# A change to a kernel

A Trainium2 kernel in raw Bass. Each change is traced through the code before it is run; then its result is given, and at the end why.

## The inputs

From the reference program:

~~~python
kernel_name = 'mk_seq_postln_d2_jaxref_r8_29ec37'
~~~

The reference program's inputs, by name, type and shape:

~~~text
L0_attn_resid_pre: float32 [8, 256, 128]
L0_attn_W_Q: float32 [16, 128, 64]
L0_attn_b_Q: float32 [16, 64]
L0_attn_W_K: float32 [16, 128, 64]
L0_attn_b_K: float32 [16, 64]
L0_attn_W_V: float32 [16, 128, 64]
L0_attn_b_V: float32 [16, 64]
L0_attn_W_O: float32 [16, 64, 128]
L0_attn_b_O: float32 [128]
L0_attn_ln1_w: float32 [128]
L0_attn_ln1_b: float32 [128]
L0_attn_ln2_w: float32 [128]
L0_attn_ln2_b: float32 [128]
L0_ffn_Wr: float32 [128, 16]
L0_ffn_br: float32 [16]
L0_ffn_W1: float32 [16, 128, 256]
L0_ffn_b1: float32 [16, 256]
L0_ffn_W2: float32 [16, 256, 128]
L0_ffn_b2: float32 [16, 128]
L1_attn_W1: float32 [1, 128]
L1_attn_b1: float32 [128]
L1_attn_W2: float32 [256, 128]
L1_ffn_wqkv: float32 [2, 128, 1536]
L1_ffn_q_scale: float32 [2, 64]
L1_ffn_k_scale: float32 [2, 64]
L1_ffn_wo: float32 [2, 512, 128]
L1_ffn_ln_g: float32 [2, 128]
L1_ffn_ln_b: float32 [2, 128]
L1_ffn_w1: float32 [2, 128, 682]
L1_ffn_b1: float32 [2, 682]
L1_ffn_w2: float32 [2, 341, 128]
L1_ffn_b2: float32 [2, 128]
~~~

## The kernel

This version passes the check below. Parts that the changes do not touch are left out, as marked.

~~~python
import concourse.bass as bass
from concourse import mybir
from contextlib import ExitStack
F32 = mybir.dt.float32
BF16 = mybir.dt.bfloat16
I32 = mybir.dt.int32
ALU = mybir.AluOpType
ACT = mybir.ActivationFunctionType
AX = mybir.AxisListType
P = 128
D = 128
B, S = 8, 256
TB = S // P
NT = B * TB
CH = 4
NC = NT // CH
EPS = 1e-5
H0, DH = 16, 64
# ... lines 19 to 21 left out
NE, HE = 16, 256
# ... lines 23 to 27 left out
TURN_BANKS, UP_BANKS, DOWN_BANKS = (0, 1, 6), (2, 3), (4, 5, 7)
WROW = HE + KE
LAYERS, H1, WIN = 2, 8, 64
INNER = H1 * DH
PAIRS1 = H1 // 2
# ... lines 33 to 42 left out
def build_program(nc, A, out):
    with ExitStack() as ctx:
        def sb(name, shape, dt=F32):
            return ctx.enter_context(nc.sbuf_tensor(name, shape, dt))
        def sem(name):
            return ctx.enter_context(nc.semaphore(name))
# ... lines 49 to 51 left out
        ident = sb("ident", [P, P])
# ... lines 53 to 83 left out
        qks = sb("qks", [P, 2, LAYERS, DH])
        rot = sb("rot", [P, LAYERS, 4, TB, DH])
        stream = sb("stream", [P, 3 * NT, D])
# ... lines 87 to 90 left out
        big = sb("big", [P, SLOTS * S])
# ... lines 92 to 99 left out
        def carve(which, dims, dt=F32):
# ... lines 101 to 109 left out
        def from_scratch(*dims):
            return carve(1, dims)
        xT = sb("xT", [P, NT * P])
# ... lines 113 to 116 left out
        rstd = sb("rstd", [P, 4, CH])
        x_in = [sem(f"x_in{c}") for c in range(NC)]
        w_in = sem("w_in")
        rows_zero = sem("rows_zero")
        rows_in = [sem(f"rows_in{i}") for i in range(2)]
        qkv_in, wo_in, bias_in = sem("qkv_in"), sem("wo_in"), sem("bias_in")
        const_ready = sem("const_ready")
        vec_ps = sem("vec_ps")
        vec_ready = sem("vec_ready")
        VEC_TURNED = 1
        bo_ps = sem("bo_ps")
        phase_done = sem("phase_done")
        xt_done = sem("xt_done")
        START_BANKS = (4, 5, 7, 4)
        def apart(eng):
            eng.wait_ge(const_ready, 1)
# ... lines 133 to 139 left out
        rows_var, rows_rstd, a_xn, a_tr = (sem(n) for n in ("rows_var", "rows_rstd", "a_xn", "a_tr"))
        xn = x3
        bv_wide = acc[:, 0:PAIRS0, :]
        bv_ready = sem("bv_ready")
        bo_ready = sem("bo_ready")
# ... lines 145 to 156 left out
        outside_dve, outside_pe = sem("outside_dve"), sem("outside_pe")
        XSUM, VDIAG, VOUT, TURNED = 1, 2, 3, 4
        VTOT, VPROJ, TURN = 1, 2, 3
        nb = [from_scratch(4) for i in range(2)]
# ... lines 161 to 163 left out
        d_fill = sem("d_fill")
        xd = nc.dram_tensor("routed_in", (NE * EROWS, D), F32, kind="Internal").ap()
        xd_fill = xd.rearrange("(g p r) d -> p g (r d)", g=SLOTS, p=P)
        staged = [sem(f"b_staged{i}") for i in range(4)]
        (b_zero, b_qk, b_qksb, b_v, b_vsb, b_s, b_nb, b_e, b_r, b_p, b_t0, b_t1, b_pt0, b_pt1, b_z, b_zsb) = (
            sem(f"b_{n}") for n in ("zero", "qk", "qksb", "v", "vsb", "s", "nb", "e", "r", "p", "t0", "t1",
# ... lines 170 to 174 left out
        def later(count):
            return not isinstance(count, int) or count > 0
# ... lines 177 to 200 left out
        (c_x0, c_o, c_mid, c_u, c_var, c_rstd, c_x1, c_xtps, c_xt, c_lg, c_sub, c_exp,
         c_acc) = (sem(f"c_{n}") for n in (
# ... lines 203 to 239 left out
        x_tile = [sem(f"x_tile{i}") for i in range(XB)]
        o_tile = [sem(f"o_tile{i}") for i in range(3)]
# ... lines 242 to 250 left out
        (d_w1s, d_tiles, d_w, d_b1, d_route, d_rank, d_sent, d_tr, d_xT, d_up, d_g, d_down, d_out) = (
            sem(f"d_{n}") for n in ("w1s", "tiles", "w", "b1", "route", "rank", "sent", "tr", "xT", "up", "g", "down", "out"))
        got_in = [sem(f"got{b}") for b in range(6)]
        at[0] = 0
        def two(make, *dims):
            return [make(*dims) for _ in range(2)]
        rn = two(from_big, TB)
        nrm = two(from_big, TB, D)
        xnT = [from_big(2 * S) for _ in range(4)]
        rel = two(from_big, TB * S)
        zb = two(from_big, S)
        az = two(from_big, S)
        sp = two(from_big, S)
        x2_at = at[0]
        x2 = [from_big(TB, D) for _ in range(B)]
        OUT0_BANK = 1
        (e_var, e_rstd, e_nrm, e_xnps, e_xn, e_sim, e_rel, e_ctr, e_log, e_sp,
         e_o, e_y, e_yvar, e_yrstd) = (sem(f"e_{n}") for n in (
             "var", "rstd", "nrm", "xnps", "xn", "sim", "rel", "ctr", "log",
             "sp", "o", "y", "yvar", "yrstd"))
        def batch_live(b):
            return 0 <= b < B
        def run_batches(batch, last):
            for b in range(-2, last + 1):
                batch(b)
        at[0], at[1] = 0, 0
        qkT1 = two(from_big, 2, PAIRS1, S)
        at[0] = x2_at
        v1_odd = from_big(TB, INNER)
        vmid = two(from_big, INNER)
        sq1 = two(from_big, INNER)
        t1 = two(from_big, INNER)
        t2 = two(from_big, INNER)
        assert at[0] <= GOT_AT
        at[0] = GOT_AT
        qk_first = from_big(2 * INNER)
# ... lines 287 to 302 stand in the diff
        h2T = from_scratch(S)
# ... lines 304 to 317 stand in the diff
            return not isinstance(m, int) or 0 <= m < UNITS
        QK_BANK = (4, 6, 3, 5)
        V_BANK = (4, 5)
        TURN_QK = ((4, 2), (6, 7))
        SCORES = ((0, 1), (2, 3), (0, 1), (2, 3))
        TURN_P = ((7, 6), (1, 0))
        Z_BANK = (7, 5)
        OUT_BANK, SHIFT_BANK, NORMED_BANK, FFN_BANK = 5, 2, 4, 6
        HIDDEN = ((1, 0), (3, 7))
        RANK = (1, 0, 3, 2)
        def x_bank(m):
            return bank((3, 4)[m] if m < 2 else 1)
        def scores_both(a):
            lo, hi = SCORES[a]
            return psum[:, lo:hi + 1, 0:S]
# ... lines 333 to 336 left out
        def rotated(m, i):
            return f_rot, m * 4 + i + 1, m
        def projected_v(m, t):
            return f_v[t], m + 1, m
        def turned(m, half_):
            return f_trs, m * 4 + 2 * half_ + 2, m
        def scored(m, a):
            return f_e, m * 4 + RANK[a] + 1, m
        def turned_p(m, half_, r):
            return (f_pt0, f_pt1)[r], m * 2 + half_ + 1, m
        def summed(m, half_):
            return f_zsb, m * 2 + half_ + 1, m
# ... lines 349 to 354 left out
        ENDS_AFTER = {UNITS - 1: (0,), UNITS: (1,), UNITS + 1: (2,), UNITS + 2: (3,), UNITS + 3: (4,)}
        def turned_probs(half_, r):
            return bank(TURN_P[half_][r]).rearrange("p (b n) -> p b n", n=DH)
        def turned_probs_half(half_, r):
            return pt1[half_].rearrange("p a h t n -> p (a h t) n")[:, :, r * DH:(r + 1) * DH]
        spare = w_qkv0[:, :, :].rearrange("p a n -> p (a n)")
        wqkv1s = (wqkv1[:, :], spare[:, 0:3 * INNER])
# ... lines 362 to 387 left out
        out_sem = sem("out_sem")
# ... lines 389 to 391 left out
        def _(sp_):
# ... lines 393 to 401 left out
            for j, name in enumerate("QKV"):
                for h in range(2):
                    o = j * P + h * DH
                    sp_.dma_start(w_qkv0[:, :, o:o + DH],
                                  A[f"L0_attn_W_{name}"].rearrange("(a two) d k -> two d a k", two=2)[h]).then_inc(qkv_in, 16)
# ... lines 407 to 413 left out
            def stage(b, a, g, s):
# ... lines 415 to 418 left out
                sp_.dma_start(xst[s][:], xT[:, bass.ds(b * S, S)]).then_inc(staged[s], 16)
                fill(g)
            def fill(g):
                sp_.dma_start(xd_fill[:, bass.ds(g, 1), :].rearrange("p a n -> p (a n)"), zfill[:]).then_inc(d_fill, 16)
# ... lines 423 to 425 left out
            def rows(r, n, src, w=P):
                sp_.dma_start(vrows[1][r:r + n, 0:w], src).then_inc(rows_in[1], 16)
# ... lines 428 to 435 left out
            def load(dst, src):
                sp_.dma_start(dst, src).then_inc(w_in, 16)
# ... lines 438 to 446 left out
            for j, name in enumerate(("q", "k")):
                load(qks[:, j], A[f"L1_ffn_{name}_scale"].rearrange("a b -> (a b)").partition_broadcast(P)
                     .rearrange("p (a b) -> p a b", a=LAYERS))
            layer1_load(load, 0, ("qk", "v", "o", "f1", "f2"))
            for g in range(4):
                fill(g)
            with sp_.Fori(1, B) as b:
                with sp_.Fori(0, PAIRS0 // 4) as pp:
                    for r in range(4):
                        stage(b, pp * 4 + r, b * PAIRS0 + pp * 4 + r, r)
# ... lines 457 to 465 left out
            layer1_load(second, 1, ("qk", "v", "o", "f1", "f2"))
            sp_.wait_ge(layer_in, 7 * 16)
            for ready in (f_wqk, f_wv, f_wwo, f_wf1, f_wf2):
                sp_.sem_inc(ready, UNITS)
# ... lines 470 to 472 left out
            def fetch(j):
# ... lines 474 to 476 left out
                sp_.dma_start(xtile[j % XB], xd[bass.ds(row, P), :]).then_inc(x_tile[j % XB], 16)
            def put(j, n):
                sp_.wait_ge(d_out, j + n)
                sp_.dma_start(od[j * P:(j + n) * P, :].rearrange("(t p) d -> p t d", p=P),
                              otile[:, j % 6:j % 6 + n, :]).then_inc(o_tile[j // 2 % 3], 16)
            for j in range(TILES + XB):
                if j < TILES:
                    fetch(j)
# ... lines 485 to 490 stand in the diff
                sp_.dma_start(outc[:, o:o + n, :], x5[:, o:o + n, :]).then_inc(out_sem, 16)
            sp_.wait_ge(out_sem, 16 * len(ENDS))
        @block.gpsimd
        def _(pool):
            def row_rstd(c):
                pool.wait_ge(rows_var, c + 1)
                pool.tensor_tensor(rstd[:, c, :], ve[:, c, :], mhalf[:, 0:CH], ALU.pow).then_inc(rows_rstd, 1)
            pool.memset(ident[:], 0.0)
# ... lines 499 to 502 left out
            pool.affine_select(out=ident[:], in_=ident[:], compare_op=ALU.not_equal, fill=1.0, base=0,
# ... lines 504 to 516 left out
            pool.affine_select(out=batch_rows[:], in_=batch_rows[:], compare_op=ALU.is_ge, fill=0.0, base=0,
                               pattern=[[-H0, B]], channel_multiplier=1)
# ... lines 519 to 522 left out
            pool.affine_select(out=band[:], in_=band[:], compare_op=ALU.is_ge, fill=NEG, base=WIN,
                               pattern=[[0, TB], [1, P]], channel_multiplier=-1)
            pool.affine_select(out=batch_rows[:], in_=batch_rows[:], compare_op=ALU.is_ge, fill=0.0, base=H0 - 1,
                               pattern=[[H0, B]], channel_multiplier=-1)
# ... lines 527 to 530 left out
            pool.memset(band[0:WIN, 1, WIN:P], 0.0)
            pool.affine_select(out=lower[:], in_=lower[:], compare_op=ALU.is_ge, fill=0.0, base=-1,
                               pattern=[[1, P]], channel_multiplier=-1)
            pool.tensor_copy(identb[:], ident[:])
# ... lines 535 to 551 left out
            def normalise(g, s, t):
# ... lines 553 to 555 left out
                pool.tensor_tensor(y, y, rs[s][:, t, :].unsqueeze(2).to_broadcast([P, 2, n]), ALU.mult).then_inc(b_p, 1)
# ... lines 557 to 576 left out
            def ln_rstd(c, which):
                k = 2 * (c % 2) + which
                pool.tensor_tensor(rstd[:, k, :], ve[:, k, :], mhalf[:, 0:CH], ALU.pow).then_inc(c_rstd, 1)
            def residual(c):
                pool.wait_ge(c_mid, c + 1)
                pool.tensor_tensor(uC[c % 2], mid[c % 2], x0[:, c * CH:(c + 1) * CH, :], ALU.add).then_inc(c_u, 1)
# ... lines 583 to 613 left out
            def first_weights(j):
# ... lines 615 to 617 left out
                pool.tensor_copy(w1s[j % 3], w1all[:, bass.ds(expert, 1), :].rearrange("p a n -> p (a n)")
# ... lines 619 to 627 left out
            def gather(b):
                for t in range(b * TB, (b + 1) * TB):
                    for k in range(2):
                        pool.indirect_dma_start(out=got[k][t], out_offset=None, in_=od,
                                                in_offset=bass.IndirectOffsetOnAxis(ap=backi[:, k, t:t + 1], axis=0)
                                                ).then_inc(got_in[b % 6], 16)
            def norm_rstd(b):
                pool.wait_ge(e_var, b + 1)
                pool.tensor_tensor(rstd[:, b % 2, :], ve[:, b % 2, :], mhalf[:, 0:2 * TB], ALU.pow).then_inc(e_rstd, 1)
            def end_rstd(b):
                pool.wait_ge(e_yvar, b + 1)
                pool.tensor_tensor(rstd[:, 2 + b % 2, 0:TB], ve[:, 2 + b % 2, 0:TB], mhalf[:, 0:TB],
                                   ALU.pow).then_inc(e_yrstd, 1)
            def batch(b):
                if batch_live(b): norm_rstd(b)
# ... lines 643 to 656 stand in the diff
                j, t = 1 - i // 2, i % 2
                if later(m * 2 - 2):
                    pool.wait_ge(f_tr, m * 2 - 2)
                pool.wait_ge(f_rot, m * 4 + i + 1)
                pool.tensor_tensor(qk[m % 2][t][:, j * INNER:(j + 1) * INNER], t1[i % 2], t2[i % 2],
                                   ALU.add).then_inc(f_add, 1)
            def inverse_norm(m, j):
# ... lines 664 to 681 stand in the diff
                pool.wait_ge(f_var, m + 1)
                pool.tensor_tensor(rstd[:, 0, 0:TB], ve[:, 0, 0:TB], mhalf[:, 0:TB], ALU.pow).then_inc(f_rstd, 1)
            def normalise1(m, a):
                if not live(m):
                    return
# ... lines 687 to 719 stand in the diff
                                   ALU.pow).then_inc(rows_rstd, 1)
            def last_rstds():
# ... lines 722 to 736 stand in the diff
        def _(act):
            act.wait_ge(vec_ps, 1)
            act.activation(vec[:, 0:R_B1], bank(6)[:, 0:R_B1], ACT.Copy)
            act.drain()
            act.activation(w_qkv0[:, :, 3 * P], vec[:, R_BQ:R_BQ + PAIRS0], ACT.Copy, scale=DH ** -0.5)
            act.activation(w_qkv0[:, :, 3 * P + 1], vec[:, R_BK:R_BK + PAIRS0], ACT.Copy)
            act.activation(bv_wide, vec[:, R_BV:R_BV + PAIRS0].unsqueeze(2).to_broadcast([P, PAIRS0, P]),
                           ACT.Copy).then_inc(bv_ready, 1)
            act.drain()
            for c in range(NC):
                act.wait_ge(a_tr, c + 1)
                act.activation(xT[:, c * CH * P:(c + 1) * CH * P], bank(START_BANKS[c]), ACT.Identity,
                               scale=vec[:, R_LN1W:R_LN1W + 1], bias=vec[:, R_LN1B:R_LN1B + 1]).then_inc(xt_done, 1)
            def qk_out(g, r):
# ... lines 751 to 753 left out
                if later(g - 1):
                    act.wait_ge(b_s, g - 1)
                act.activation(qT[s][:], bank(6)[:, 0:S], ACT.Identity, bias=w[:, 3 * P:3 * P + 1],
                               scale=DH ** -0.5)
                act.activation(kT[s][:], bank(6)[:, S:2 * S], ACT.Identity,
                               bias=w[:, 3 * P + 1:3 * P + 2]).then_inc(b_qksb, 1)
            def expo(g, s, t):
                act.wait_ge(b_nb, g + 1)
                if later(g - 1):
                    act.wait_ge(b_t1, g - 1)
                for h in range(2):
                    last = act.activation(pr[s][:, t, h, :], scores_of(s)[:, h, t * S:(t + 1) * S], ACT.Exp,
                                          bias=nb[s][:, 2 * t + h:2 * t + h + 1],
                                          accum_out=sm[s][:, 2 * t + h:2 * t + h + 1])
                last.then_inc(b_e, 1)
            def probs_out(g):
                act.wait_ge(b_t0, g + 1)
                if later(g):
# ... lines 772 to 784 left out
            def turned_out_x1(c):
                act.wait_ge(c_xtps, c + 1)
                act.activation(xT[:, c * CH * P:(c + 1) * CH * P], bank(4 + c % 2), ACT.Copy).then_inc(c_xt, 1)
            def doubled(c):
                act.wait_ge(c_x1, c + 1)
                act.activation(base[:, c * CH:(c + 1) * CH, :].rearrange("p t d -> p (t d)"),
                               acc[:, c * CH:(c + 1) * CH, :].rearrange("p t d -> p (t d)"), ACT.Copy,
                               scale=2.0).then_inc(c_acc, 1)
# ... lines 793 to 810 left out
            def gelu(j):
# ... lines 812 to 814 left out
                for kt in range(KE):
                    last = act.activation(gE[j % 3][:, kt, :], bank(UP_BANKS[j % 2])[:, kt * P:(kt + 1) * P], ACT.Gelu,
                                          bias=w1s[j % 3][:, HE + kt:HE + kt + 1])
                last.then_inc(d_g, 1)
# ... lines 819 to 833 left out
            def counter_out(b):
# ... lines 835 to 844 left out
                act.activation(a, a, ACT.Ln, bias=onecol[:]).then_inc(e_log, 1)
# ... lines 846 to 849 left out
            def shift_in(m):
# ... lines 851 to 853 left out
                act.wait_ge(f_xT, m + 1)
                if later(m - 2):
                    act.wait_ge(f_vps[0], m - 2)
                act.activation(hT[s][0:64, :], x_bank(m)[0:64, 0:S], ACT.Copy)
                act.activation(hT[s][64:P, 1:S], x_bank(m)[64:P, 0:S - 1], ACT.Copy).then_inc(f_hT, 1)
            def square(m, i):
                if not live(m):
                    return
                act.wait_ge(f_qk, m * 4 + i + 1)
                if later(m * 4 + i - 1):
                    act.wait_ge(f_rot, m * 4 + i - 1)
                act.activation(sq1[i % 2], bank(QK_BANK[i]), ACT.Square).then_inc(f_sq, 1)
            def value_out(m, t):
# ... lines 867 to 869 left out
                if later(m * 2 - 2):
                    act.wait_ge(f_z, m * 2 - 2)
                act.activation(v1[m % 2][:, t, :], bank(V_BANK[t]), ACT.Copy).then_inc(f_v[t], 1)
            def turned_out(m, half_):
                if not live(m):
                    return
                act.wait_ge(f_tr, m * 2 + half_ + 1)
                if later(m * 4 - 4):
                    act.wait_ge(f_s, m * 4 - 4)
                for u in range(2):
                    act.activation(qkT1[m % 2][:, :, 2 * half_:2 * half_ + 2, u * P:(u + 1) * P],
                                   bank(TURN_QK[half_][u]).rearrange("p (j b n) -> p j b n", j=2, b=2),
                                   ACT.Copy).then_inc(f_trs, 1)
            def expo(m, a):
                if not live(m):
                    return
                act.wait_ge(f_nb, m * 4 + RANK[a] + 1)
                if later(m * 2 + a // 2 - 1):
                    act.wait_ge(f_t, m * 2 + a // 2 - 1)
# ... lines 889 to 897 stand in the diff
                    return
                act.wait_ge(f_t, m * 2 + half_ + 1)
                if later(m):
                    act.wait_ge(f_z, m * 2 + half_ - 1)
                act.activation(turned_probs_half(half_, 0), turned_probs(half_, 0), ACT.Copy).then_inc(f_pt0, 1)
            def z_out(m, half_):
                if not live(m):
                    return
                act.wait_ge(f_z, m * 2 + half_ + 1)
                if later(m - 1):
                    act.wait_ge(f_wo, m - 1)
                act.activation(oT1[m % 2][:, 2 * half_:2 * half_ + 2, :].rearrange("p a n -> p (a n)"),
                               bank(Z_BANK[half_]), ACT.Copy).then_inc(f_zsb, 1)
            def normed_out(m):
# ... lines 912 to 915 left out
                if later(m):
                    act.wait_ge(f_a, m)
                act.activation(h2T[:], bank(NORMED_BANK)[:, 0:S], ACT.Identity,
                               scale=lvec(m)[:, 0:1], bias=lvec(m)[:, 1:2]).then_inc(f_h2, 1)
            def gelus(m):
# ... lines 921 to 923 left out
                if later(m):
                    act.wait_ge(f_hg, m)
                for c, (o, w) in enumerate(FCH):
                    last = act.activation(gl[0:w, c, :], hidden_bank(1, c), ACT.Gelu, bias=lvec(m)[0:w, 5 + c:6 + c])
                last.then_inc(f_gl, 1)
# ... lines 929 to 962 left out
        def _(pe):
            pe.wait_ge(const_ready, 1)
            pe.wait_ge(rows_in[0], 16 * N_ROWS[0])
            pe.transpose(bank(6)[:, 0:P], vrows[0][:], ident[:]).then_inc(vec_ps, 1)
# ... lines 967 to 1086 left out
            pe.transpose(bank(4)[:, 0:P], outside[:], ident[:]).then_inc(outside_pe, 1)
# ... lines 1088 to 1099 left out
            pe.transpose(bank(0)[:, 0:P], vrows[1][:], ident[:]).then_inc(vec_ps, 1)
# ... lines 1101 to 1146 left out
            def turn_tile(j):
# ... lines 1148 to 1150 left out
                pe.transpose(bank(TURN_BANKS[j % 3])[:, 0:P], xtile[j % XB], ident[:]).then_inc(d_tr, 1)
# ... lines 1152 to 1179 left out
            def turn0(b):
# ... lines 1181 to 1183 left out
                for t in range(TB):
                    pe.transpose(bank(0)[:, t * P:(t + 1) * P], x2[b][:, t, :], ident[:])
                    mm = pe.transpose(bank(0)[:, S + t * P:S + (t + 1) * P], nrm[b % 2][:, t, :], ident[:])
# ... lines 1187 to 1210 left out
                    mm = pe.matmul(o, sp[b % 2][:, t * P:(t + 1) * P], w2c[:, 1, :], start=False, stop=True)
                mm.then_inc(e_o, 1)
            def batch(b):
                if batch_live(b - 1): counter(b - 1)
                if batch_live(b): similarities(b)
                if batch_live(b - 2): out0(b - 2)
                if batch_live(b + 1): turn0(b + 1)
# ... lines 1218 to 1231 stand in the diff
                    return
                if i == 0:
                    pe.wait_ge(f_wqk, m + 1)
                    pe.wait_ge(f_hT, m + 1)
                    freed(pe, (f_h2, m - 3, m - 4), turned(m - 2, 0), projected_v(m - 3, 0), rotated(m - 1, 0))
                elif i == 1:
                    freed(pe, (f_x, m - 4 + B, m - 5), turned(m - 2, 1), turned_p(m - 3, 0, 1), rotated(m - 1, 1))
                elif i == 2:
                    freed(pe, (f_gl, m - 3, m - 4), scored(m - 2, 3), scored(m - 2, 1), rotated(m - 1, 2))
                else:
                    freed(pe, projected_v(m - 1, 1), (f_xm, m - 2, m - 3), summed(m - 3, 1), rotated(m - 1, 3))
                j, t = 1 - i // 2, i % 2
                pe.matmul(bank(QK_BANK[i]), hT[m % 3][:, t * P:(t + 1) * P], wqkv1s[m // B][:, j * INNER:(j + 1) * INNER],
                          start=True, stop=True).then_inc(f_qk, 1)
            def project_v(m, t):
# ... lines 1247 to 1250 left out
                else:
                    pe.wait_ge(f_wv, m + 1)
                    freed(pe, (f_xm, m - 1, m - 2), summed(m - 2, 1), rotated(m, 3))
                pe.matmul(bank(V_BANK[t]), hT[m % 3][:, t * P:(t + 1) * P], wqkv1s[m // B][:, 2 * INNER:3 * INNER],
                          start=True, stop=True).then_inc(f_vps[t], 1)
            def turn_qk(m, half_):
                if not live(m):
                    return
                if half_ == 0:
# ... lines 1260 to 1266 stand in the diff
                    freed(pe, turned_p(m - 1, 0, 1), rotated(m + 1, 1), rotated(m, 1))
                    freed(pe, turned_p(m - 1, 0, 0), (f_gl, m - 2, m - 3), summed(m - 2, 0), turned(m - 1, 1))
                for j in range(2):
                    for b_ in range(2):
                        for t in range(TB):
                            for r in range(2):
                                rows = slice(r * DH, (r + 1) * DH)
                                o = (j * PAIRS1 + 2 * half_ + b_) * P
                                c = (j * 2 + b_) * P + t * DH
                                mm = pe.transpose(bank(TURN_QK[half_][r])[:, c:c + DH], qk[m % 2][t][rows, o:o + P],
                                                  ident[rows, rows])
                mm.then_inc(f_tr, 1)
            def scores1(m, a):
                if not live(m):
                    return
                pe.wait_ge(f_trs, m * 4 + 2 * (a // 2) + 2)
# ... lines 1283 to 1285 left out
                elif a == 0:
                    freed(pe, turned_p(m - 1, 1, 1), (f_hg, m - 2, m - 3), scored(m - 1, 2))
                    freed(pe, (f_hT, m + 3, m + 2), turned_p(m - 1, 1, 0), (f_hg, m - 2, m - 3), scored(m - 1, 2),
                          (f_hT, m + 2, m + 1), (f_hT, m + 1, m))
# ... lines 1290 to 1292 left out
                for u in range(2):
                    for h in range(2):
                        rows = slice(h * DH, (h + 1) * DH)
                        pe.matmul(bank(SCORES[a][h])[u * WIN:(u + 1) * WIN, 0:S], identb[rows, rows],
                                  (band if u == h else band_swapped)[rows].rearrange("p t n -> p (t n)"),
                                  start=True, stop=False, skip_group_check=True)
                for t in range(TB):
                    for u in range(2):
                        for h in range(2):
# ... lines 1302 to 1304 left out
                            elif t == 1:
                                keys, n = k[:, WIN:3 * WIN], P
                            else:
                                keys, n = k[:, 0:WIN], WIN
                            o = u * P + t * WIN
                            mm = pe.matmul(bank(SCORES[a][h])[u * WIN:(u + 1) * WIN, t * P:t * P + n],
                                           qkT1[s][h * DH:(h + 1) * DH, 0, a, o:o + WIN], keys, start=False, stop=True,
                                           skip_group_check=True)
                mm.then_inc(f_s, 1)
            def turn_probs1(m, half_):
                if not live(m):
                    return
                pe.wait_ge(f_p, m * 2 + half_ + 1)
                pe.wait_ge(f_pp, m * 2 + half_ + 1)
                if half_ == 0:
                    freed(pe, (f_gl, m - 1, m - 2), summed(m - 1, 0), turned(m, 1))
                    freed(pe, rotated(m + 2, 1), (f_x, m - 2 + B, m - 3), turned(m, 1))
                else:
                    freed(pe, (f_hg, m - 1, m - 2), scored(m, 2))
                for a in range(2):
                    for h in range(2):
                        for t in range(TB):
                            for r in range(2):
                                rows = slice(r * DH, (r + 1) * DH)
                                mm = pe.transpose(turned_probs(half_, r)[:, (a * 2 + h) * TB + t, :],
                                                  p1[2 * half_ + a][rows, h, t, :], ident[rows, rows])
                mm.then_inc(f_t, 1)
            def values1(m, half_):
                if not live(m):
                    return
                s = m % 2
                pe.wait_ge(f_pt0, m * 2 + half_ + 1)
                pe.wait_ge(f_pt1, m * 2 + half_ + 1)
# ... lines 1338 to 1344 stand in the diff
                for a in range(2):
                    for v, t, o, n in ((v1[s][:, 0, :], 0, 0, P), (vmid[s], 1, 0, WIN), (v1[s][:, 1, :], 1, WIN, WIN)):
                        for h in range(2):
                            c = a * S + t * P + o
                            d = (2 * (2 * half_ + a) + h) * DH
                            mm = pe.matmul(bank(Z_BANK[half_])[h * DH:(h + 1) * DH, c:c + n], v[:, d:d + DH],
                                           pt1[half_][:, a, h, t, o:o + n], start=True, stop=True, skip_group_check=True)
                mm.then_inc(f_z, 1)
            def attn_out(m):
# ... lines 1354 to 1356 left out
                pe.wait_ge(f_zsb, m * 2 + 2)
                for t in range(TB):
                    for a in range(PAIRS1):
                        mm = pe.matmul(bank(OUT_BANK)[:, t * P:(t + 1) * P], oT1[m % 2][:, a, t * P:(t + 1) * P],
                                       wo1s[m // B][:, a, :], start=(a == 0), stop=(a == PAIRS1 - 1))
                mm.then_inc(f_wo, 1)
            def shift_mid(m):
                if not live(m):
                    return
                pe.wait_ge(f_xm, m + 1)
                freed(pe, scored(m + 1, 3), (f_hn, m, m - 1), scored(m, 3))
                o = shifted()
                pe.matmul(o, shift[:], xm[m % 2][:, :, DH:P], start=True, stop=False, skip_group_check=True)
                pe.matmul(o[:, 1, :], carry[:], xm[m % 2][:, 0, DH:P], start=False, stop=True,
                          skip_group_check=True).then_inc(f_sh, 1)
            def turn_normed(m):
                if not live(m):
                    return
                pe.wait_ge(f_hn, m + 1)
                freed(pe, turned(m + 2, 0), projected_v(m + 1, 0), projected_v(m, 0))
                for t in range(TB):
                    mm = pe.transpose(bank(NORMED_BANK)[:, t * P:(t + 1) * P], hn[:, t, :], ident[:])
# ... lines 1379 to 1450 left out
        def _(dve):
            def ln_stats(src, n, k, ready):
# ... lines 1453 to 1458 left out
                dve.tensor_scalar(ve[:, k, 0:n], mv[:, k, 0:n, 1], EPS, None, ALU.add).then_inc(ready, 1)
            def ln_apply(dst, src, n, k):
                for t in range(n):
                    last = dve.tensor_scalar(dst(t), src(t), mv[:, k, t, 0:1], rstd[:, k, t:t + 1],
# ... lines 1463 to 1480 left out
            dve.tensor_tensor(bo_all[:], bo_all[:], bank(5)[:, 0:D], ALU.add).then_inc(bo_ready, 1)
# ... lines 1482 to 1493 left out
            def z_out(g):
                dve.wait_ge(b_z, g + 1)
                apart(dve)
                dve.tensor_copy(zT[:, g, :], bank(7)[:, S:2 * S]).then_inc(b_zsb, 1)
            def inverse_sums(g, s, t):
                dve.wait_ge(b_e, g * 2 + t + 1)
                if later(g - 1):
                    dve.wait_ge(b_p, g * 2 - 2)
                dve.reciprocal(rs[s][:, t, :], sm[s][:, 2 * t:2 * t + 2]).then_inc(b_r, 1)
            def probs_out(g):
                dve.wait_ge(b_t1, g + 1)
                if later(g):
                    dve.wait_ge(b_z, g)
                dve.tensor_copy(turned_half(1), turned_bank(1)).then_inc(b_pt1, 1)
            def mask_scores(g, s):
                dve.wait_ge(b_s, g + 1)
                diagonal = scores_of(s).rearrange("p h (b n) -> p h b n", n=P)[:, :, 0:4:3, :]
                dve.tensor_tensor(diagonal, diagonal, mask, ALU.mult)
                dve.drain()
            def neg_max(g, s, t):
                if t == 0:
                    dve.tensor_reduce(nb[s][:, 0:2], scores_of(s)[:, :, 0:P + 1], AX.X, ALU.max, negate=True)
                else:
                    dve.tensor_reduce(nb[s][:, 2:4], scores_of(s)[:, :, S:2 * S], AX.X, ALU.max,
                                      negate=True).then_inc(b_nb, 1)
            def v_out(g, r):
                dve.wait_ge(b_v, g + 1)
                if later(g - 3):
                    dve.wait_ge(b_z, g - 3)
                dve.tensor_copy(vS[r][:], bank(7)[:, 0:S].rearrange("p (t n) -> p t n", t=TB)).then_inc(b_vsb, 1)
            def slot(g, r, q):
# ... lines 1525 to 1531 left out
                if slot_live(g + 2): inverse_sums(g + 2, s, 1)
                if isinstance(g, int) and g == -2:
                    dve.wait_ge(outside_pe, VPROJ)
                    dve.tensor_tensor(vout[:], bank(5)[:, 0:D].unsqueeze(1).to_broadcast([P, B, D]),
                                      batch_rows[:].unsqueeze(2).to_broadcast([P, B, D]), ALU.mult).then_inc(outside_dve, 1)
                if slot_live(g + 2): v_out(g + 2, (r + 2) % 4)
            run_slots(dve, slot)
            dve.wait_ge(outside_pe, TURN)
# ... lines 1540 to 1545 stand in the diff
                        dve.tensor_tensor(rot[:, la, 2 * j, t, :], tab[:, 2 * j, t, :], qks[:, j, la, :], ALU.mult)
                        for a, b_ in ((0, 32), (32, 0)):
                            dve.tensor_tensor(rot[:, la, 2 * j + 1, t, a:a + 32], tab[:, 2 * j + 1, t, a:a + 32],
                                              qks[:, j, la, b_:b_ + 32], ALU.mult)
            dve.wait_ge(c_x0, 1)
            def mid_stats(c):
                dve.wait_ge(c_o, c + 1)
                dve.tensor_tensor(mid[c % 2], bank(6 + c % 2).rearrange("p (t d) -> p t d", t=CH),
                                  x3[:, c * CH:(c + 1) * CH, :], ALU.add)
                dve.drain().then_inc(c_mid, 1)
                ln_stats(lambda t: mid[c % 2][:, t, :], CH, 2 * (c % 2), c_var)
                for t in range(CH):
                    dve.scalar_tensor_tensor(acc[:, c * CH + t, :], mid[c % 2][:, t, :], mv[:, 2 * (c % 2), t, 0:1], ln2w[:],
                                             ALU.subtract, ALU.mult)
                dve.drain()
            def post_stats(c):
# ... lines 1562 to 1564 left out
                for t in range(CH):
                    dve.scalar_tensor_tensor(y[:, t, :], y[:, t, :], rstd[:, 2 * (c % 2), t:t + 1], uC[c % 2][:, t, :],
                                             ALU.mult, ALU.add)
# ... lines 1568 to 1573 left out
            def select(c):
                dve.wait_ge(c_lg, c + 1)
                dve.tensor_tensor(chunk(lg, c), bank(2 + c % 2)[:, 0:CH * NE].rearrange("p (t e) -> p t e", t=CH),
                                  br[:].unsqueeze(1).to_broadcast([P, CH, NE]), ALU.add)
# ... lines 1578 to 1697 left out
            def out_tile(j):
# ... lines 1699 to 1701 left out
                dve.tensor_tensor(otile[:, j % 6, :], bank(DOWN_BANKS[j % 3])[:, 0:D], w2s[j % 6][:, KE * D:(KE + 1) * D],
                                  ALU.add).then_inc(d_out, 1)
# ... lines 1704 to 1726 left out
            def norm_stats(b):
# ... lines 1728 to 1735 left out
                dve.tensor_scalar(ve[:, k, 0:TB], mv[:, k, 0:TB, 1], EPS, None, ALU.add).then_inc(e_var, 1)
            def normed(b):
# ... lines 1738 to 1744 left out
                for t in range(TB):
                    last = dve.tensor_scalar(nrm[k][:, t, :], acc[:, b * TB + t, :], mv[:, k, t, 0:1], rn[k][:, t:t + 1],
                                             ALU.subtract, ALU.mult)
                last.then_inc(e_nrm, 1)
            def softplus(b):
# ... lines 1750 to 1752 left out
                dve.scalar_tensor_tensor(sp[b % 2][:], zb[b % 2][:], 0.0, az[b % 2][:], ALU.max, ALU.add).then_inc(e_sp, 1)
            def end_stats(b):
                y = x2[b]
                dve.wait_ge(e_o, b + 1)
                dve.tensor_tensor(y[:], y[:], bank(OUT0_BANK)[:, 0:S].rearrange("p (t d) -> p t d", t=TB), ALU.add)
                dve.drain().then_inc(e_y, 1)
                ln_stats(lambda t: y[:, t, :], TB, 2 + b % 2, e_yvar)
            def end_apply(b):
                dve.wait_ge(e_yrstd, b + 1)
                ln_apply(lambda t: x3[:, b * TB + t, :], lambda t: x2[b][:, t, :], TB, 2 + b % 2).then_inc(f_x, 1)
# ... lines 1763 to 1769 left out
            def fixed_parts():
                for s in range(3):
                    dve.memset(hT[s][64:P, 0:1], 0.0)
# ... lines 1773 to 1775 left out
            def rotate(m, i):
# ... lines 1777 to 1779 left out
                dve.wait_ge(f_sq, m * 4 + i + 1)
                o3 = lambda v: v.rearrange("p (h k) -> p h k", k=DH)
                dve.tensor_reduce(ssx[:, t, j * H1:(j + 1) * H1, 0], o3(sq1[i % 2]), AX.X, ALU.add)
                if later(m * 4 + i - 1):
                    dve.wait_ge(f_add, m * 4 + i - 1)
                src = o3(bank(QK_BANK[i]))
                o1, o2 = o3(t1[i % 2]), o3(t2[i % 2])
# ... lines 1787 to 1818 stand in the diff
                dve.wait_ge(f_e, m * 4 + RANK[a] + 1)
                if a % 2:
                    dve.reciprocal(rs1[a][:], sm1[a][:]).then_inc(f_r, 1)
                    return
                dve.reciprocal(rs1[a][:], sm1[a][:])
                dve.drain()
                dve.tensor_tensor(p1[a], p1[a], rs1[a].unsqueeze(3).to_broadcast([P, 2, TB, P]), ALU.mult).then_inc(f_p, 1)
            def probs_out(m, half_):
                if not live(m):
                    return
                dve.wait_ge(f_t, m * 2 + half_ + 1)
                if later(m):
                    dve.wait_ge(f_z, m * 2 + half_ - 1)
                dve.tensor_copy(turned_probs_half(half_, 1), turned_probs(half_, 1)).then_inc(f_pt1, 1)
            def residual_mid(m):
                if not live(m):
                    return
                dve.wait_ge(f_wo, m + 1)
                dve.tensor_tensor(xm[m % 2][:], stream[:, bass.ds(m * TB, TB), :],
                                  bank(OUT_BANK)[:, 0:S].rearrange("p (t d) -> p t d", t=TB), ALU.add).then_inc(f_xm, 1)
            def residual_out(m):
# ... lines 1840 to 1842 left out
                dve.tensor_tensor(stream[:, bass.ds(m * TB + NT, TB), :], xm[m % 2][:],
                                  bank(FFN_BANK)[:, 0:S].rearrange("p (t d) -> p t d", t=TB), ALU.add).then_inc(f_x, 1)
            def mid_parts(m, t):
                return xm[m % 2][:, t, 0:DH], shifted()[:, t, :]
            def stats_mid(m):
                if not live(m):
                    return
                dve.wait_ge(f_sh, m + 1)
# ... lines 1851 to 1857 left out
                dve.tensor_scalar(ve[:, 0, 0:TB], mv[:, 0, 0:TB, 1], EPS, None, ALU.add).then_inc(f_var, 1)
            def normed_mid(m):
                if not live(m):
                    return
                dve.wait_ge(f_rstd, m + 1)
                if later(m):
                    dve.wait_ge(f_h2ps, m)
                for t in range(TB):
                    for k, part in enumerate(mid_parts(m, t)):
                        last = dve.tensor_scalar(hn[:, t, k * DH:(k + 1) * DH], part, mv[:, 0, t, 0:1], rstd[:, 0, t:t + 1],
                                                 ALU.subtract, ALU.mult)
                last.then_inc(f_hn, 1)
            def gate(m):
# ... lines 1871 to 1874 left out
                if later(m):
                    dve.wait_ge(f_w2, m)
                for c, (o, w) in enumerate(FCH):
                    last = dve.scalar_tensor_tensor(hg[0:w, c, :], hidden_bank(0, c), lvec(m)[0:w, 2 + c:3 + c],
                                                    gl[0:w, c, :], ALU.add, ALU.mult)
                last.then_inc(f_hg, 1)
            def finish(e):
# ... lines 1882 to 1884 left out
                dve.tensor_tensor(y, y, x3[:, o:o + n, :], ALU.add)
# ... lines 1886 to 1892 left out
            def step(n):
                normalise1(n - 2, 0)
                normalise1(n - 2, 3)
                residual_mid(n - 3)
                rotate(n, 1)
                stats_mid(n - 3)
                normalise1(n - 2, 2)
                gate(n - 4)
                normed_mid(n - 3)
                probs_out(n - 2, 0)
# ... lines 1903 to 1909 stand in the diff
                if n == UNITS + 3:
                    finish_apply(3)
                residual_out(n - 4)
                norm_floor(n, 0)
                normalise1(n - 1, 1)
                neg_max(n - 1, 3)
                rotate(n + 1, 0)
                neg_max(n - 1, 2)
                if n > UNITS - 1 and n < UNITS + 3:
                    finish_apply(n - UNITS)
                for e in ENDS_AFTER.get(n, ()):
                    finish(e)
                if n == UNITS + 3:
# ... lines 1923 to 1949 left out
def rotary_tables():
    import numpy as np
    half = np.arange(0, DH, 2, dtype=np.float32)
# ... lines 1953 to 1957 left out
    scale = (base[None, :] ** power[:, None]).astype(np.float32)
# ... lines 1959 to 1977 left out
~~~

## The check

Each version is built for the chip and then run in the instruction-level simulator with its race detector on. The run must end, and the outputs must be finite and agree with the reference within bounds. A version can fail by a data race, a semaphore race, a deadlock, NaN or inf, wrong values, a read of memory that it has not written, or a refusal by the build. The simulator fills memory that was never written with NaN and refuses most reads of bytes that still belong to an earlier tile.

## Change 1, to the kernel above

~~~diff
--- before.py
+++ after.py
@@ -287,16 +287,13 @@
         qk_odd = two(from_big, 2 * INNER)
         v1 = [from_big(TB, INNER), v1_odd]
         qk = [[qk_first, from_big(2 * INNER)], qk_odd]
-        xc = from_scratch(TB, D)
         hT = [from_scratch(S) for _ in range(3)]
         p1 = [from_scratch(2, TB, P) for _ in range(PAIRS1)]
         pt1 = [from_scratch(2, 2, TB, P) for _ in range(2)]
         ssx = from_scratch(TB, 2 * H1, 2)
         ss = from_scratch(TB, 2 * H1)
         rqk = from_scratch(TB, 2 * H1)
-        rq8 = two(from_scratch, TB, H1)
-        nrq8 = two(from_scratch, TB, H1)
-        mx1, nb1, sm1, rs1 = ([from_scratch(2, TB) for _ in range(PAIRS1)] for _ in range(4))
+        nb1, sm1, rs1 = ([from_scratch(2, TB) for _ in range(PAIRS1)] for _ in range(3))
         oT1 = two(from_scratch, PAIRS1, S)
         xm = two(from_scratch, TB, D)
         hn = from_scratch(TB, D)
@@ -304,14 +301,15 @@
         gl = from_scratch(3, S)
         hg = from_scratch(3, S)
         UNITS = LAYERS * B
-        (f_xc, f_xT, f_hT, f_qk, f_sq, f_rot, f_add, f_ss, f_rk, f_kn, f_rq, f_rq8, f_tr, f_trs,
-         f_s, f_nb, f_e, f_p, f_r, f_pp, f_vm, f_t, f_pt0, f_pt1, f_z, f_zsb, f_wo, f_xm, f_sh, f_var, f_rstd, f_hn,
+        (f_xT, f_hT, f_qk, f_sq, f_rot, f_add, f_ss, f_kn, f_qn, f_tr, f_trs,
+         f_s, f_nb, f_e, f_p, f_r, f_pp, f_t, f_pt0, f_pt1, f_z, f_zsb, f_wo, f_xm, f_sh, f_var, f_rstd, f_hn,
          f_h2ps, f_h2, f_g, f_a, f_gl, f_hg, f_w2, f_x, f_wqk, f_wv, f_wwo, f_wf1, f_wf2) = (
              sem(f"f_{n}") for n in (
-                 "xc", "xT", "hT", "qk", "sq", "rot", "add", "ss", "rk", "kn", "rq", "rq8", "tr",
-                 "trs", "s", "nb", "e", "p", "r", "pp", "vm", "t", "pt0", "pt1", "z", "zsb", "wo", "xm", "sh", "var", "rstd",
+                 "xT", "hT", "qk", "sq", "rot", "add", "ss", "kn", "qn", "tr",
+                 "trs", "s", "nb", "e", "p", "r", "pp", "t", "pt0", "pt1", "z", "zsb", "wo", "xm", "sh", "var", "rstd",
                  "hn", "h2ps", "h2", "g", "a", "gl", "hg", "w2", "x", "wqk", "wv", "wwo", "wf1", "wf2"))
         f_vps, f_v = ([sem(f"f_{n}{t}") for t in range(TB)] for n in ("vps", "v"))
+        f_vm = [sem(f"f_vm{s}") for s in range(2)]
         layer_in = sem("layer_in")
         h_out = sem("h_out")
         def live(m):
@@ -485,6 +483,17 @@
                 if j >= XB and (j - XB) % 2:
                     put(j - XB - 1, 2)
             put(TILES - 1, 1)
+            def window_values(m):
+                s = m % 2
+                sp_.wait_ge(f_v[1], m + 1)
+                if later(m * 2 - 2):
+                    sp_.wait_ge(f_z, m * 2 - 2)
+                sp_.dma_start(vmid[s][0:WIN, :], v1[s][0:WIN, 1, :]).then_inc(f_vm[s], 16)
+                sp_.wait_ge(f_v[0], m + 1)
+                sp_.dma_start(vmid[s][WIN:P, :], v1[s][WIN:P, 0, :]).then_inc(f_vm[s], 16)
+            sp_.wait_ge(f_x, B)
+            for m in range(UNITS):
+                window_values(m)
             outc = out.rearrange("b (t p) d -> p (b t) d", p=P)
             for e, (o, n) in enumerate(ENDS):
                 sp_.wait_ge(h_out, e + 1)
@@ -643,14 +652,6 @@
                 if batch_live(b + 2): gather(b + 2)
                 if batch_live(b - 4): end_rstd(b - 4)
             half = mhalf[:].rearrange("p (t h) -> p t h", t=TB)
-            def copy_x(m):
-                if not live(m):
-                    return
-                pool.wait_ge(f_x, m + 1)
-                if later(m):
-                    pool.wait_ge(f_xT, m)
-                apart(pool)
-                pool.tensor_copy(xc[:], stream[:, bass.ds(m * TB, TB), :]).then_inc(f_xc, 1)
             def add_rot(m, i):
                 if not live(m):
                     return
@@ -664,18 +665,17 @@
                 if not live(m):
                     return
                 pool.wait_ge(f_ss, m * 2 + 2 - j)
-                if j == 0 and later(m):
-                    pool.wait_ge(f_rq8, m)
                 o = rqk[:, :, j * H1:(j + 1) * H1]
-                pool.tensor_tensor(o, ss[:, :, j * H1:(j + 1) * H1], half, ALU.pow).then_inc((f_rq, f_rk)[j], 1)
-            def scale_keys(m):
-                if not live(m):
-                    return
+                pool.tensor_tensor(o, ss[:, :, j * H1:(j + 1) * H1], half, ALU.pow)
                 pool.drain()
+            def scale(m, j):
+                if not live(m):
+                    return
                 for t in range(TB):
-                    kk = qk[m % 2][t][:, INNER:].rearrange("p (h k) -> p h k", h=H1)
-                    last = pool.tensor_tensor(kk, kk, rqk[:, t, H1:].unsqueeze(2).to_broadcast([P, H1, DH]), ALU.mult)
-                last.then_inc(f_kn, 1)
+                    y = qk[m % 2][t][:, j * INNER:(j + 1) * INNER].rearrange("p (h k) -> p h k", h=H1)
+                    last = pool.tensor_tensor(y, y, rqk[:, t, j * H1:(j + 1) * H1].unsqueeze(2).to_broadcast([P, H1, DH]),
+                                              ALU.mult)
+                last.then_inc((f_qn, f_kn)[j], 1)
             def ln_rstd(m):
                 if not live(m):
                     return
@@ -687,33 +687,20 @@
                 pool.wait_ge(f_r, m * 2 + a // 2 + 1)
                 pool.tensor_tensor(p1[a], p1[a], rs1[a].unsqueeze(3).to_broadcast([P, 2, TB, P]),
                                    ALU.mult).then_inc(f_pp, 1)
-            def window_values(m):
-                if not live(m):
-                    return
-                s = m % 2
-                for t in range(TB):
-                    pool.wait_ge(f_v[t], m + 1)
-                if later(m * 2 - 2):
-                    pool.wait_ge(f_z, m * 2 - 2)
-                pool.tensor_copy(vmid[s][0:WIN, :], v1[s][0:WIN, 1, :])
-                pool.drain()
-                pool.tensor_copy(vmid[s][WIN:P, :], v1[s][WIN:P, 0, :])
-                pool.drain().then_inc(f_vm, 1)
             def step(n):
                 add_rot(n - 1, 2)
                 inverse_norm(n - 1, 1)
                 normalise1(n - 2, 1)
                 add_rot(n - 1, 3)
-                scale_keys(n - 1)
+                inverse_norm(n - 1, 0)
                 normalise1(n - 2, 3)
+                scale(n - 1, 1)
+                scale(n - 1, 0)
                 ln_rstd(n - 3)
                 for e in ENDS_AFTER.get(n - 1, ()):
                     end_rstd1(e)
                 add_rot(n, 0)
-                inverse_norm(n - 1, 0)
                 add_rot(n, 1)
-                window_values(n - 2)
-                copy_x(n + 2)
             def end_rstd1(e):
                 pool.wait_ge(rows_var, NC + e + 1)
                 pool.tensor_tensor(rstd[:, 2 + e % 2, :], ve[:, 2 + e % 2, :], mhalf[:, 0:CH],
@@ -722,15 +709,13 @@
                 end_rstd(6)
                 end_rstd(7)
             run_batches(batch, 5)
-            copy_x(0)
+            apart(pool)
             batch(6)
             add_rot(0, 0)
             batch(7)
             add_rot(0, 1)
-            copy_x(1)
             batch(8)
             batch(9)
-            copy_x(2)
             run_steps(step, last_rstds)
             end_rstd1(4)
         @block.scalar
@@ -889,9 +874,7 @@
                 for t in range(TB):
                     for h in range(2):
                         last = act.activation(p1[a][:, h, t, :], bank(SCORES[a][h])[:, t * P:(t + 1) * P], ACT.Exp,
-                                              bias=nb1[a][:, h, t:t + 1],
-                                              scale=rq8[m % 2][:, t, 2 * a + h:2 * a + h + 1],
-                                              accum_out=sm1[a][:, h, t:t + 1])
+                                              bias=nb1[a][:, h, t:t + 1], accum_out=sm1[a][:, h, t:t + 1])
                 last.then_inc(f_e, 1)
             def probs_out(m, half_):
                 if not live(m):
@@ -1218,14 +1201,14 @@
             def turn_x(m):
                 if not live(m):
                     return
-                pe.wait_ge(f_xc, m + 1)
+                pe.wait_ge(f_x, m + 1)
                 if m == 1:
                     pe.wait_ge(f_rot, 1)
                 else:
                     freed(pe, turned_p(m - 3, 1, 0), (f_hg, m - 4, m - 5), scored(m - 3, 2), scored(m - 3, 0),
                           (f_hT, m, m - 1))
                 for t in range(TB):
-                    mm = pe.transpose(x_bank(m)[:, t * P:(t + 1) * P], xc[:, t, :], ident[:])
+                    mm = pe.transpose(x_bank(m)[:, t * P:(t + 1) * P], stream[:, m * TB + t, :], ident[:])
                 mm.then_inc(f_xT, 1)
             def project1(m, i):
                 if not live(m):
@@ -1260,7 +1243,7 @@
                     if m == 0:
                         pe.wait_ge(e_y, B)
                     pe.wait_ge(f_kn, m + 1)
-                    pe.wait_ge(f_add, m * 4 + 4)
+                    pe.wait_ge(f_qn, m + 1)
                     freed(pe, projected_v(m - 1, 0), rotated(m + 1, 0), rotated(m, 0))
                     freed(pe, (f_hn, m - 1, m - 2), scored(m - 1, 3), scored(m - 1, 1), turned(m - 1, 0))
                 else:
@@ -1338,7 +1321,7 @@
                 if half_ == 0:
                     pe.wait_ge(f_v[0], m + 1)
                     pe.wait_ge(f_v[1], m + 1)
-                    pe.wait_ge(f_vm, m + 1)
+                    pe.wait_ge(f_vm[s], 32 * (m // 2 + 1))
                     freed(pe, turned(m + 1, 1), turned_p(m, 0, 0))
                 else:
                     freed(pe, rotated(m + 2, 3), projected_v(m + 1, 1), (f_xm, m, m - 1), projected_v(m, 1))
@@ -1540,6 +1523,8 @@
             dve.tensor_copy(outsideT[:], bank(4)[:, 0:P]).then_inc(outside_dve, 1)
             end_phase(dve, 2)
             dve.wait_ge(w_in, 16 * N_W)
+            dve.tensor_scalar(qks[:, 0], qks[:, 0], 8.0, None, ALU.mult)
+            dve.drain()
             for la in range(LAYERS):
                 for j in range(2):
                     for t in range(TB):
@@ -1787,32 +1772,24 @@
                 ca = rot[:, m // B, 2 * j, t, :].unsqueeze(1).to_broadcast([P, H1, DH])
                 cb = rot[:, m // B, 2 * j + 1, t, :].unsqueeze(1).to_broadcast([P, H1, DH])
                 dve.tensor_tensor(o1, src, ca, ALU.mult)
-                dve.tensor_tensor(o2[:, :, 0:32], src[:, :, 32:64], cb[:, :, 0:32], ALU.mult)
-                dve.tensor_tensor(o2[:, :, 32:64], src[:, :, 0:32], cb[:, :, 32:64], ALU.mult).then_inc(f_rot, 1)
+                halves = lambda v: v.rearrange("p h (s k) -> p h s k", s=2)
+                dve.tensor_tensor(halves(o2), halves(src)[:, :, ::-1, :], halves(cb), ALU.mult).then_inc(f_rot, 1)
             def norm_floor(m, j):
                 if not live(m):
                     return
                 dve.drain()
                 if later(m):
-                    dve.wait_ge((f_rq, f_rk)[j], m)
+                    dve.wait_ge((f_qn, f_kn)[j], m)
                 dve.tensor_reduce(ss[:, :, j * H1:(j + 1) * H1], ssx[:, :, j * H1:(j + 1) * H1, :], AX.X, ALU.max
                                   ).then_inc(f_ss, 1)
-            def query_scales(m):
-                if not live(m):
-                    return
-                dve.wait_ge(f_rq, m + 1)
-                if later(m - 1):
-                    dve.wait_ge(f_e, m * 4 - 4)
-                dve.tensor_scalar(rq8[m % 2][:], rqk[:, :, 0:H1], 8.0, None, ALU.mult)
-                dve.tensor_scalar(nrq8[m % 2][:], rqk[:, :, 0:H1], -8.0, None, ALU.mult).then_inc(f_rq8, 1)
             def neg_max(m, a):
                 if not live(m):
                     return
                 dve.wait_ge(f_s, m * 4 + RANK[a] + 1)
-                dve.tensor_reduce(mx1[a][:], scores_both(a).rearrange("p h (t n) -> p h t n", t=TB), AX.X, ALU.max)
-                dve.drain()
-                dve.tensor_tensor(nb1[a][:], mx1[a][:], nrq8[m % 2][:, :, 2 * a:2 * a + 2].rearrange("p t h -> p h t"),
-                                  ALU.mult).then_inc(f_nb, 1)
+                if later(m):
+                    dve.wait_ge(f_e, m * 4 + RANK[a] - 3)
+                dve.tensor_reduce(nb1[a][:], scores_both(a).rearrange("p h (t n) -> p h t n", t=TB), AX.X, ALU.max,
+                                  negate=True).then_inc(f_nb, 1)
             def normalise1(m, a):
                 if not live(m):
                     return
@@ -1903,7 +1880,6 @@
                 rotate(n, 2)
                 norm_floor(n, 1)
                 probs_out(n - 2, 1)
-                query_scales(n - 1)
                 neg_max(n - 1, 1)
                 neg_max(n - 1, 0)
                 rotate(n, 3)
~~~

### Trace

1. Hunks in order.
   - Allocation: `xc`, `rq8`, `nrq8` and `mx1` leave scratch, so later scratch tiles move down.
   - Semaphores: `f_xc`, `f_rk`, `f_rq`, `f_rq8` go, `f_qn` comes, `f_vm` becomes one per slot.
   - SP: `window_values(m)` becomes two DMAs, v1 to vmid.
   - Pool: `copy_x` goes; `scale(m, j)` covers keys and queries; the step order changes; one `apart(pool)` remains.
   - ACT: `expo` loses its scale.
   - PE: `turn_x` reads `stream`; `turn_qk` waits on `f_qn`; `values1` waits `32 * (m // 2 + 1)`.
   - DVE: `qks[:, 0]` times 8; `rotate` uses a reversed half axis; `norm_floor` waits on `f_qn`/`f_kn`; `neg_max` negates in the reduce; `query_scales` goes.

2. Scratch shift. `hT[0]` now starts where `xc` did. The f tiles are carved after `at[0], at[1] = 0, 0`. All printed phase-e tiles come from `from_big`, and the gathers of phase e need the routed outputs of phase d. The call site of `fixed_parts` is left out; nothing printed makes the moved bytes live. Total space shrinks.

3. `turn_x` source. Does `stream` tile `m*TB` hold the unit's input at `f_x >= m+1`? For m=0..7, `end_apply` writes `x3` and increments once per batch, eight in all. Unit 8 reads tile NT, written by `residual_out(0)`, which makes `f_x` 9 = m+1. Unit 15 reads the output of unit 7 at `f_x` 16. Units 8 and up write at 2*NT or later, so these tiles are not rewritten by it. The operand stays fp32 in SBUF, legal for TensorE.

4. Do the PSUM banks of `turn_x` lose an ordering that `f_xc` gave? m=1 has `pe.wait_ge(f_rot, 1)` for bank 4. From m=3 the `freed` list names the probability turn, the gate, two scores and the previous `f_hT`, all explicit. At m=2 bank 1 was `OUT0_BANK`. The old `copy_x(2)` followed pool `batch(9)`, whose `end_rstd(5)` proved only `e_yvar >= 6`. It never covered `end_stats(6)` or `end_stats(7)`, so their protection had to be elsewhere. The PE order there is left out. The indirect wait lost for batches up to 5 is weaker than what batch 7 needs on that same bank; a small risk remains.

5. Pool startup. `add_rot(0, 0)` no longer sits behind `f_x >= 1`. It waits on `f_rot` 1, which needs `f_sq`, `f_qk`, `f_hT`, `f_xT`, and so `f_x` 1. The ordering is carried transitively.

6. Window DMAs, m=0: SP first waits `f_x >= B`. vmid overlays x2, whose last reads are by `end_apply`, so eight increments free it. m=0 waits `f_v[1]` 1 and `f_v[0]` 1, then the DMAs copy `v1[s][0:WIN,1]` and `v1[s][WIN:P,0]`, the same mapping as before. m=2 waits `f_z >= 2`: both halves of unit 0. m=15 waits `f_z >= 28`: unit 13 finished. vmid reuse is closed.

7. Can early engine increments pass the vmid wait? Each slot sees 32 per unit: m=0 waits 32, m=2 waits 64, m=14 and m=15 wait 256. The Trainium skill's DMA page warns that in-flight DMAs on one semaphore can fill one another's count. Here the wait asks for the full sum of both DMAs. Unit m+2 issues on that semaphore only after `values1(m)` finished, so no third DMA contributes. `v1[s]` is overwritten by `value_out(m+2)` only after `f_z >= 2m+2`, hence after both DMAs landed. SP issues output copies only after all units; nothing printed makes a unit wait for `out_sem`.

8. `scale` data. `inverse_norm(n-1, 1)` writes `rqk` and drains; `add_rot(n-1, 3)` finishes the queries; `inverse_norm(n-1, 0)` writes and drains. Both `scale` calls follow that drain, so `rqk` and all four `qk` pieces are visible. Each Q7 core handles the same partitions throughout. `f_kn` and `f_qn` each rise once per unit. The next `rqk` write waits on `f_ss`, which `norm_floor` raises only after its own wait on `f_kn` or `f_qn`, so it comes after the scale reads.

9. `norm_floor(m, j)` waits for `scale(m-1, j)`, later than the read of `ss`. Could it block? At DVE step n it waits `f_kn >= n`. Pool step n needs `f_ss` 2n from DVE step n-1, `f_rot` 4n from step n-1, and `f_r` from `normalise1(n-2, 3)`, the second DVE call of step n. All precede `norm_floor(n, 1)`. `rotate(n, 2)` wants `f_add` 4n+1; pool reaches that `add_rot(n, 0)` after `ln_rstd(n-3)`, fed by `stats_mid(n-3)` ahead of it. No cycle there.

10. Keys are now scaled after pool `normalise1(n-2, 3)`. Could PE `turn_qk(n-1, 0)` wait on scores queued behind it? DVE must pass `neg_max(n-2, 2)` to reach the required reciprocal. With m=n-1, the old `freed` list already holds `(f_hn, m - 1, m - 2)`, meaning `normed_mid(n-3)`. That call stands later in DVE step n than `normalise1(n-2, 3)`. The new waiting chain therefore ends no later than one already met.

11. Arithmetic. `sq1` squares the raw projection, so multiplying the q scale by 8 leaves the norm alone. `qks[:, 0]` is loaded under `w_in`, scaled and drained before `rot` is formed, once, for both layers. Scores become 8·rq·q·k, and `expo` takes exp(score − max). Row scaling commutes with the maximum as it is positive. Only the band term loses the factor 8·rq. The value of `NEG` is left out; as a mask it still only has to dominate bounded cosine scores.

12. `neg_max` overwrites `nb1[a]`, read by the previous `expo`. For m=1, a=1 it waits `f_e >= 1`; a=2 waits 4; for m=15, a=3 it waits 59 = 14*4+3. These match `(m-1)*4+RANK+1`. One PSUM input and an fp32 SBUF output are legal. Removing `rq8` removes only its own waits.

13. `rotate`. `halves(src)[:, :, ::-1, :]` puts input half 1 into output half 0 and the reverse, times `cb` in output order. It equals the two old instructions. The pattern is partition plus [8, 2, 32] with one negative step. `tensor_tensor` in `mask_scores` already uses three free dims, and the Trainium skill's SBUF page records VectorE reading with a backward step (in SBUF); the address stays in one bank. Whether slicing accepts `::-1` is not printed.

14. Weighing. No step gave a certain fault. The residual doubts are bank 1 at `turn_x(2)` and the reversed slice. The riskiest new access is the DMA into vmid, closed by `sp_.wait_ge(f_x, B)`, the `f_z` wait and `pe.wait_ge(f_vm[s], 32 * (m // 2 + 1))`. The forecast is a pass.

Verdict before the run: it passes the check (chance of passing: 79 in 100).

### Result

The version passed the check. It also gave the right result on a Trainium2 chip.

## Why change 1 passed

A near version failed with a data race:

~~~text
RaceCondition: Single-core race (core 0)
WRITE(big) without proper synchronization with prior op READ(big) which is DVE instruction #1140, but this WRITE is only synchronized with DVE instructions through #1134. The current op is SDMA packets on HWDGE queue of SP (qSPDynamicHW) engines 0,1,2,3,4,5,6,7,8,9,10,11,12,13,14,15 (#317 on engine 0).
[cut]
~~~

From that version to this one:

~~~diff
--- before.py
+++ after.py
@@ -492,4 +492,5 @@
                 sp_.wait_ge(f_v[0], m + 1)
                 sp_.dma_start(vmid[s][WIN:P, :], v1[s][WIN:P, 0, :]).then_inc(f_vm[s], 16)
+            sp_.wait_ge(f_x, B)
             for m in range(UNITS):
                 window_values(m)
~~~

The delicate place is the first DMA into `vmid[0]`. `vmid` is carved from `big` starting at `x2_at`, after `v1_odd`. `v1_odd` takes 2*512 = 1024 elements, so it lies over `x2[0..3]` (256 each). `vmid[0]` lies over `x2[4]` and `x2[5]`, and `vmid[1]` over `x2[6]` and `x2[7]`.

For unit 0, `f_v[1]` and `f_v[0]` at 1 trace back to `f_x` 1 through `turn_x`, and `rotated(m, 3)` in `project_v` likely adds `f_rot` 4. Nothing printed places `rotate(0, 3)` behind the last `end_apply` calls, so `f_v[1]` at 1, all that the first DMA waits for, does not show that `end_apply(4)` or `end_apply(5)` has finished reading. The rule comes from the code: a DMA into reused bytes must wait until their last compute reader has finished. `sp_.wait_ge(f_x, B)` does so, because each of the 8 `end_apply` calls adds one.

The near version lacks exactly this line. Its message names a WRITE(big) from the SP queue against a READ(big) by DVE #1140, ordered only through #1134. The pair is likely the first `vmid[0]` DMA and an `end_apply` read of `x2[4]` or `x2[5]`.

In the kernel before the change, Pool made the copy only after `add_rot(n - 1, 3)` and its `f_rot` wait. That likely placed it behind those DVE reads, but where `end_apply` is called is left out.

The trace in hindsight. The forecast was right. Step 6 decided it: `vmid` overlays `x2`, `end_apply` reads last, and eight increments of `f_x` free the bytes. Step 7 rightly closes the slot counts at 32, 64 and 256. Step 4 rested on left-out PE order and step 11 on the unprinted `NEG`; step 2 rested on the unprinted call site of `fixed_parts`. The pass settles the build's acceptance of `::-1` and the band without the 8·rq factor within the check's bounds. It reports no race on bank 1 at `turn_x(2)`, and the chip run also gave the right result, though one run does not prove that ordering.

To carry over. When a copy moves from a compute engine's queue to a DMA queue, list what the old queue position had already waited for, and check that the new queue waits for the last reader of every tile that the destination overlays.
